# A change to a kernel

A Trainium2 kernel in raw Bass. Each change is traced through the code before it is run; then its result is given, and at the end why.

## The inputs

From the reference program:

~~~python
kernel_name = 'mk_dlrm_tower_d1_rec_r8_1d3df1'
~~~

The reference program's inputs, by name, type and shape:

~~~text
dense_ctx: float32 [1024, 16]
ids: int32 [1024, 39]
tbl_0: float32 [125000, 16]
tbl_1: float32 [125000, 16]
tbl_2: float32 [1000, 16]
tbl_3: float32 [1250, 16]
tbl_4: float32 [12500, 16]
tbl_5: float32 [1250, 16]
tbl_6: float32 [12500, 16]
tbl_7: float32 [12500, 16]
tbl_8: float32 [125000, 16]
tbl_9: float32 [125000, 16]
tbl_10: float32 [1000, 16]
tbl_11: float32 [125000, 16]
tbl_12: float32 [125000, 16]
tbl_13: float32 [1000, 16]
tbl_14: float32 [1250, 16]
tbl_15: float32 [125000, 16]
tbl_16: float32 [1000, 16]
tbl_17: float32 [1250, 16]
tbl_18: float32 [12500, 16]
tbl_19: float32 [12500, 16]
tbl_20: float32 [12500, 16]
tbl_21: float32 [1250, 16]
tbl_22: float32 [1250, 16]
tbl_23: float32 [1250, 16]
tbl_24: float32 [1250, 16]
tbl_25: float32 [12500, 16]
tbl_26: float32 [12500, 16]
tbl_27: float32 [12500, 16]
tbl_28: float32 [12500, 16]
tbl_29: float32 [1250, 16]
tbl_30: float32 [1000, 16]
tbl_31: float32 [1250, 16]
tbl_32: float32 [12500, 16]
tbl_33: float32 [1250, 16]
tbl_34: float32 [12500, 16]
tbl_35: float32 [1250, 16]
tbl_36: float32 [12500, 16]
tbl_37: float32 [12500, 16]
tbl_38: float32 [1000, 16]
W_top1: float32 [400, 512]
b_top1: float32 [512]
W_top2: float32 [512, 256]
b_top2: float32 [256]
W_top3: float32 [256, 1]
L0_rec_f0: float32 [1521, 128]
L0_rec_f1: float32 [4992, 128]
L0_rec_f2: float32 [4992, 128]
~~~

## The kernel

This version passes the check below. Parts that the changes do not touch are left out, as marked.

~~~python
import numpy as np
import concourse.bass as bass
from concourse import mybir
from concourse.alu_op_type import AluOpType as ALU
from contextlib import ExitStack
FP32 = mybir.dt.float32
F32R = mybir.dt.float32r
INT32 = mybir.dt.int32
ACT = mybir.ActivationFunctionType
AX = mybir.AxisListType
P = 128
B, F, D, M, DENSE = 1024, 39, 16, 128, 16
H1, H2 = 512, 256
GROUPS = B // P
TILES = D
TQ = 4
QUADS = TILES // TQ
COLS = TQ * P
ROT = F // 2 + 1
RPC = 3
CHUNKS = -(-ROT // RPC)
FPB = 4
BANKS = -(-F // FPB)
RING = 4
SLOTS = TILES * BANKS
ACT_BANKS = ((1, 4, 6, 9), (1, 4, 6, 9))
BLK = 8
NBLK = P // BLK
NARR = 8
FX = F + 1
ALL_QUADS = GROUPS * QUADS
HALF = D // 2
XW = RPC * F + 1
def bank_features(u):
    return range(FPB * u, min(F, FPB * u + FPB))
def features_of(act, i, u=BANKS):
    return sum(len(bank_features(k)) for k in range(u) if (k in ACT_BANKS[i % 2]) == act)
def features_before(act, i, u=0):
    return sum(features_of(act, k) for k in range(i)) + (features_of(act, i, u) if u else 0)
NA, ND = features_before(True, TILES), features_before(False, TILES)
SUMS = max(features_of(True, i) for i in range(2)) + 2
def halvings(n):
    steps, left = [], []
    while n > 1:
        steps.append((0, n // 2, n // 2))
        if n % 2:
            left.append(n - 1)
        n //= 2
    while len(left) > 1:
        steps.append((0, left.pop(), 1))
    return steps if left else steps[:-1], (left or [1])[0]
def steps_before(i):
    return sum(len(halvings(features_of(True, k) + 2)[0]) for k in range(i))
QSLOTS = TQ * BANKS
T_AT, XT_AT = -16, -14
Z_AT = [-4 + 4 * c for c in range(CHUNKS)]
HI_AT = [at + 2 for at in Z_AT]
LO_AT = [at + 3 for at in Z_AT]
L0_AT = [at + 9 for at in Z_AT]
X1H_AT, X1L_AT, S0_AT = L0_AT[-1] + 1, L0_AT[-1] + 2, L0_AT[-1] + 4
DT_SLOT = 18
P2_SLOT = [27 + 4 * t for t in range(NBLK)]
S2_SLOT, S2_PER_SLOT = 114, 2
MLP1_SLOT, MLP2_SLOT, MLP3_SLOT = 140, 148, 154
S0_COPY_SLOT = 149
XP0_AT = [XT_AT - QSLOTS + 1 + k for k in range(QUADS - 1)]
XP_SLOT = [94 + 4 * q for q in range(QUADS)]
GATHER_LAST, GATHER_FROM = 8, 11
GATHER_TILES = GATHER_LAST + TILES - GATHER_FROM
def rows_of(c):
    return F * min(RPC, ROT - RPC * c)
def slabs_of(c):
    return min(RPC, ROT - RPC * c)
def build(nc, ids, dense, tables, w0, w1, w2, wt1, bt1, wt2, bt2, wt3, c_ident, c_sel, c_mask, y):
    ctx = ExitStack()
    with ctx:
        def sb(name, shape, dt=FP32):
            return ctx.enter_context(nc.sbuf_tensor(name, shape, dt))
        def pb(name, shape):
            return ctx.enter_context(nc.psum_tensor(name, shape, FP32))
        def sem(name):
            return ctx.enter_context(nc.semaphore(name))
        ident = sb("ident", [P, P])
# ... lines 84 to 93 left out
        ids_all = sb("ids_all", [P, GROUPS, F], INT32)
        xg = sb("xg", [P, F * D])
        xp = sb("xp", [P, 2, D, XW])
        xt = sb("xt", [2 * F, COLS])
        x_rot = sb("x_rot", [RPC * F, CHUNKS, COLS])
        z_hi = sb("z_hi", [RPC * F, 2, COLS], F32R)
        z_lo = sb("z_lo", [RPC * F, 2, COLS], F32R)
        x1_hi = sb("x1_hi", [M, 2, COLS], F32R)
        x1_lo = sb("x1_lo", [M, 2, COLS], F32R)
# ... lines 103 to 106 left out
        p2 = sb("p2", [M, FX, P])
        s0_acc = sb("s0_acc", [M, P])
        s0_quad = sb("s0_quad", [M, P])
        s0_in = sb("s0_in", [M, P])
        s2_in = sb("s2_in", [M, P])
        dense_sb = sb("dense_sb", [P, DENSE])
        dense_t = sb("dense_t", [P, P])
        h1 = sb("h1", [P, H1 // P, P])
        h2 = sb("h2", [P, H2 // P, P])
        y_sb = sb("y_sb", [1, P])
        w1_stage = p2[:, 0:F, :].rearrange("g f m -> g (f m)")
        z0 = parts[0:RPC * F].rearrange("p a s m -> p (a s m)")[:, 0:CHUNKS * COLS].rearrange("p (c n) -> p c n", n=COLS)
        va, vb, vs = x2[0:RPC * F, 0:CHUNKS, :], x2[0:RPC * F, CHUNKS:2 * CHUNKS, :], x2r[0:RPC * F, 0:CHUNKS, :]
        w0_twice = nc.dram_tensor("w0_twice", (2, F, 2 * F, M), FP32).ap()
        xt_rows = nc.dram_tensor("xt_rows", (2 * F, COLS), FP32).ap()
        x0_rows = nc.dram_tensor("x0_rows", (P, D, FX), FP32).ap()
        u_ps = [pb(f"u_ps{i}", [P, FPB * M]) for i in range(RING)]
        a_ps = pb("a_ps", [P, COLS])
        z_ps = pb("z_ps", [P, COLS])
        x1_ps = pb("x1_ps", [M, COLS])
        post_ps = pb("post_ps", [P, 512])
# ... lines 128 to 135 left out
        dense_in = sem("dense_in")
        gathered = sem("gathered")
        x0_rows_in = sem("x0_rows_in")
        blk_in = sem("blk_in")
        rot_in = [sem(f"rot_in{c}") for c in range(CHUNKS)]
        x2r_in0 = [sem("x2r_in0")]
        x2r_in1 = [sem(f"x2r_in1_{n}") for n in range(NARR)]
        y_out = sem("y_out")
        xt_rows_in = sem("xt_rows_in")
        zeroed = sem("zeroed")
        blk_zeroed = sem("blk_zeroed")
        v_prep = sem("v_prep")
# ... lines 148 to 150 left out
        w1_bank_ready = sem("w1_bank_ready")
        w1_lo_ready = sem("w1_lo_ready")
        xp_ready = sem("xp_ready")
        xt_ready = sem("xt_ready")
        xt_copied = sem("xt_copied")
        z_ready = sem("z_ready")
        z_hi_ready = sem("z_hi_ready")
        z_lo_ready = sem("z_lo_ready")
        l0_done = sem("l0_done")
        x1_hi_ready = sem("x1_hi_ready")
        x1_lo_ready = sem("x1_lo_ready")
        s0_reduced = sem("s0_reduced")
        s0_added = sem("s0_added")
        s0_in_ready = sem("s0_in_ready")
        u_ready = sem("u_ready")
# ... lines 166 to 168 left out
        x2_ready = sem("x2_ready")
        p2_ready = sem("p2_ready")
        p2_copied = sem("p2_copied")
        s2_ready = sem("s2_ready")
        s2_copied = sem("s2_copied")
        dt_ready = sem("dt_ready")
# ... lines 175 to 178 left out
        h2_copied = sem("h2_copied")
        y_ready = sem("y_ready")
        y_copied = sem("y_copied")
        block = ctx.enter_context(nc.Block())
        def reach(eng, s, value):
            if value > 0:
                eng.wait_ge(s, value)
        def due(j, s, at):
            if (s - at) % QSLOTS:
                return None
            m = (s - at) // QSLOTS + 1
            n = j * QUADS + m
            if m < 0 or n >= ALL_QUADS:
                return None
            return n, m % QUADS, j + m // QUADS
        def chunk_due(j, s, ats):
            for c, at in enumerate(ats):
                if due(j, s, at):
                    return (c, *due(j, s, at))
            return None
        def before_group0():
            return range(min(T_AT, Z_AT[0]) - QSLOTS, 0)
        def by_vector(j, i):
            return j == GROUPS - 1 and i == TILES - 1
        def add_up(eng, j, i):
            s = parts[:, i % 2]
            eng.wait_ge(act_part, j * NA + features_before(True, i + 1))
            eng.wait_ge(dve_part, j * ND + features_before(False, i + 1))
            steps, left = halvings(features_of(True, i) + 2)
            done = j * steps_before(TILES) + steps_before(i)
            for n, (to, of, count) in enumerate(steps):
                if n:
                    eng.wait_ge(add_step, done + n)
                eng.tensor_tensor(s[:, to:to + count], s[:, to:to + count], s[:, of:of + count],
                                  ALU.add).then_inc(add_step, 1)
            eng.wait_ge(add_step, done + len(steps))
            if i == 0:
                reach(eng, x2r_in0[0], j * NBLK * 16)
            if i == TILES // 2:
                for arrived in x2r_in1:
                    reach(eng, arrived, j * NBLK // NARR * 16)
            eng.tensor_tensor(x2[:, i, :], s[:, 0, :], s[:, left, :], ALU.add).then_inc(x2_ready, 1)
        @block.sync
        def _(sp):
# ... lines 223 to 243 left out
                sp.dma_start(wt3_sb[:], wt3.rearrange("(k p) n -> p (k n)", p=P)).then_inc(mlp_in, 16)
                sp.dma_start(bt1_sb[:], bt1.rearrange("(k p) -> p k", p=P)).then_inc(mlp_in, 16)
                sp.dma_start(bt2_sb[:], bt2.rearrange("(k p) -> p k", p=P)).then_inc(mlp_in, 16)
            def rotate(n):
                sp.wait_ge(xt_copied, n + 1)
                reach(sp, z_ready, CHUNKS * n)
                sp.dma_start(xt_rows, xt[:]).then_inc(xt_rows_in, 16)
                sp.wait_ge(xt_rows_in, 16 * (n + 1))
                for c in range(CHUNKS):
                    stretches = bass.AP(tensor=xt_rows.tensor, offset=xt_rows.offset + RPC * c * COLS,
                                        ap=[[COLS, slabs_of(c)], [COLS, F], [1, COLS]])
                    sp.dma_start(x_rot[0:rows_of(c), c, :], stretches).then_inc(rot_in[c], 16)
            def regroup(half, arrived):
                rows = BLK * HALF
                for t in range(NBLK):
                    sp.dma_start(x2r[half * rows:(half + 1) * rows, t, :],
                                 x2[BLK * t:BLK * (t + 1), half * HALF:(half + 1) * HALF, :]
                                 ).then_inc(arrived[t * len(arrived) // NBLK], 16)
            def blocks(g):
                sp.wait_ge(xp_ready, QUADS * (g + 1))
                reach(sp, blk_in, BLK * 2 * 16 * g)
                sp.dma_start(x0_rows, xp[:, g % 2, :, XW - FX:XW]).then_inc(x0_rows_in, 16)
                sp.wait_ge(x0_rows_in, 16 * (g + 1))
                reach(sp, p2_ready, NBLK * g)
                for half in range(2):
                    for b in range(BLK):
                        row = (half * BLK + b) * HALF
                        sp.dma_start(blk[row:row + HALF, :, FX * b:FX * (b + 1)],
                                     x0_rows.rearrange("(t b) d f -> b d t f", b=BLK)[b, half * HALF:(half + 1) * HALF]
                                     ).then_inc(blk_in, 16)
            def store_y(g):
                sp.wait_ge(y_copied, g + 1)
                sp.dma_start(y[bass.ts(g, P), :].rearrange("b n -> n b"), y_sb[:]).then_inc(y_out, 16)
            def last_half(g):
                sp.wait_ge(x2_ready, (g + 1) * TILES)
                reach(sp, p2_ready, NBLK * g)
                regroup(1, x2r_in1)
            rotate(0)
            rotate(1)
            sp.wait_ge(blk_zeroed, 1)
            for j in range(GROUPS):
                if j > 0:
                    last_half(j - 1)
                if j > 1:
                    store_y(j - 2)
                if QUADS * j + 2 < ALL_QUADS:
                    rotate(QUADS * j + 2)
                reach(sp, dt_ready, j)
                sp.dma_start(dense_sb[:], dense[bass.ts(j, P), :]).then_inc(dense_in, 16)
                rotate(QUADS * j + 3)
                sp.wait_ge(x2_ready, j * TILES + TILES // 2)
                reach(sp, p2_ready, NBLK * j)
                regroup(0, x2r_in0)
                blocks(j)
                for m in (4, 5):
                    if QUADS * j + m < ALL_QUADS:
                        rotate(QUADS * j + m)
            last_half(GROUPS - 1)
            store_y(GROUPS - 2)
            store_y(GROUPS - 1)
            sp.wait_ge(y_out, 16 * GROUPS)
        @block.gpsimd
        def _(pool):
            def gathers(g, first, last):
                if first == 0:
                    reach(pool, xp_ready, QUADS * g)
                for f in range(first, last):
                    pool.indirect_dma_start(xg[:, D * f:D * (f + 1)], None, tables[f],
                                            bass.IndirectOffsetOnAxis(ap=ids_all[:, g, f:f + 1], axis=0)).then_inc(gathered, 16)
            def spread(n):
                return min(F, -(-F * n // GATHER_TILES))
            pool.wait_ge(ids0_in, 16)
            gathers(0, 0, F)
            pool.wait_ge(ids_in, 16)
            gathers(1, 0, spread(TILES - GATHER_FROM))
            pool.wait_ge(v_prep, CHUNKS + 2)
            for j in range(GROUPS):
                for i in range(TILES):
                    if i < GATHER_LAST and j + 1 < GROUPS:
                        n = i + TILES - GATHER_FROM
                        gathers(j + 1, spread(n), spread(n + 1))
                    if i >= GATHER_FROM and j + 2 < GROUPS:
                        n = i - GATHER_FROM
                        gathers(j + 2, spread(n), spread(n + 1))
                    if not by_vector(j, i):
                        add_up(pool, j, i)
        @block.tensor
        def _(pe):
            def transpose_x0(n, q, g):
                pe.wait_ge(xp_ready, n + 1)
                reach(pe, z_ready, CHUNKS * n)
                for r in range(TQ):
                    last = pe.transpose(a_ps[0:RPC * F, r * P:(r + 1) * P],
                                        xp[:, g % 2, q * TQ + r, 0:RPC * F], ident[:])
                last.then_inc(xt_ready, 1)
            def layer0(n, q, c):
                if c == 0:
                    reach(pe, x1_hi_ready, n)
                    reach(pe, x1_lo_ready, n)
                    reach(pe, s0_reduced, n)
                rows, k = rows_of(c), (CHUNKS * q + c) % 2
                if n == 0:
                    pe.wait_ge(z_ready, c + 1)
                    pe.matmul(x1_ps[:], vs[0:rows, c, :], z0[0:rows, c, :],
                              start=(c == 0), stop=(c == CHUNKS - 1)).then_inc(l0_done, 1)
                    return
                pe.wait_ge(z_hi_ready, CHUNKS * (n - 1) + c + 1)
                pe.wait_ge(z_lo_ready, CHUNKS * (n - 1) + c + 1)
                terms = ((v_hi, z_hi), (v_lo, z_hi), (v_hi, z_lo))
                for i, (v, zz) in enumerate(terms):
                    last = pe.matmul(x1_ps[:], v[0:rows, c, :], zz[0:rows, k, :],
                                     start=(c == 0 and i == 0), stop=(c == CHUNKS - 1 and i == 2))
                last.then_inc(l0_done, 1)
            def layer1(j, i, u):
# ... lines 358 to 375 left out
                for k, (x1, w) in enumerate(terms):
                    last = pe.matmul(out, x1[:, q % 2, r * P:(r + 1) * P], w[:, cols], start=(k == 0), stop=(k == 2))
                last.then_inc(u_ready, 1)
            def post(g, s, banks=(post_ps,)):
                if s == DT_SLOT:
                    pe.wait_ge(dense_in, 16 * (g + 1))
                    pe.matmul(post_ps[0:DENSE, 384:512], dense_sb[:], ident[:], start=True, stop=True).then_inc(dt_ready, 1)
                if s in P2_SLOT:
                    t = P2_SLOT.index(s)
                    if t == 0:
                        pe.wait_ge(x2r_in0[0], NBLK * 16 * (g + 1))
                        pe.wait_ge(blk_in, BLK * 2 * 16 * (g + 1))
                        pe.wait_ge(dt_copied, g + 1)
# ... lines 389 to 392 left out
                    pe.matmul(banks[t % len(banks)][:, 0:BLK * FX], x2r[:, t, :], blk[:, t, :],
                              start=True, stop=True).then_inc(p2_ready, 1)
                first = (s - S2_SLOT) * S2_PER_SLOT
                if 0 <= first < F:
                    if first == 0:
                        pe.wait_ge(p2_copied, NBLK * (g + 1))
                    for f in range(first, min(F, first + S2_PER_SLOT)):
                        last = pe.matmul(post_ps[:, 0:P], w2_sb[:, f, :], p2[:, f, :], start=(f == 0), stop=(f == F - 1))
                    if f == F - 1:
                        last.then_inc(s2_ready, 1)
                if MLP1_SLOT <= s < MLP1_SLOT + H1 // P:
                    n = s - MLP1_SLOT
# ... lines 405 to 420 left out
                if s == MLP3_SLOT:
                    pe.wait_ge(h2_copied, (g + 1) * (H2 // P))
                    for k in range(H2 // P):
                        last = pe.matmul(post_ps[0:1, 0:P], wt3_sb[:, k:k + 1], h2[:, k, :],
                                         start=(k == 0), stop=(k == H2 // P - 1))
                    last.then_inc(y_ready, 1)
            def ahead(j, s):
                if due(j, s, T_AT):
                    transpose_x0(*due(j, s, T_AT))
                if chunk_due(j, s, L0_AT):
                    c, n, q, _ = chunk_due(j, s, L0_AT)
                    layer0(n, q, c)
            pe.wait_ge(ident_in, 16)
            pe.wait_ge(v_prep, CHUNKS + 2)
            for s in before_group0():
                ahead(0, s)
            pe.wait_ge(v_hi_ready, 1)
            pe.wait_ge(v_lo_ready, 1)
            pe.wait_ge(w1_hi_ready, BANKS)
            pe.wait_ge(w1_lo_ready, BANKS)
            pe.wait_ge(w2_in, 16)
            pe.wait_ge(mlp_in, 16 * 6)
# ... lines 443 to 453 left out
        @block.scalar
        def _(act):
            act.dma_start(w1_stage, w1.rearrange("(f g) m -> g f m", g=M)).then_inc(w1_in, 16)
            def permute_x0(g, q):
                act.wait_ge(gathered, 16 * F * (g + 1))
                reach(act, xt_ready, QUADS * (g - 1))
                reach(act, dve_part, ND * (g - 1))
                reach(act, act_part, NA * (g - 1))
                reach(act, x0_rows_in, 16 * (g - 1))
                act.activation(xp[:, g % 2, TQ * q:TQ * (q + 1), 0:RPC * F].rearrange("p d (r f) -> p d r f", f=F),
                               xg[:].rearrange("p (f d) -> p d f", d=D)[:, TQ * q:TQ * (q + 1), :].unsqueeze(2).broadcast_to([P, TQ, RPC, F]),
                               ACT.Copy).then_inc(xp_ready, 1)
            def ahead(j, s):
                if due(j, s, XT_AT):
                    n, q, _ = due(j, s, XT_AT)
                    act.wait_ge(xt_ready, n + 1)
                    reach(act, xt_rows_in, 16 * n)
                    act.activation(xt[:], a_ps[0:2 * F, :], ACT.Copy).then_inc(xt_copied, 1)
                if chunk_due(j, s, HI_AT) and chunk_due(j, s, HI_AT)[1] > 0:
                    c, n, q, _ = chunk_due(j, s, HI_AT)
                    rows, k = rows_of(c), (CHUNKS * q + c) % 2
                    act.wait_ge(z_ready, CHUNKS * n + c + 1)
                    reach(act, l0_done, CHUNKS * n + c - 1)
                    act.activation(z_hi[0:rows, k, :], z_ps[0:rows, :], ACT.Copy).then_inc(z_hi_ready, 1)
                if due(j, s, X1H_AT):
                    n, q, _ = due(j, s, X1H_AT)
                    act.wait_ge(l0_done, CHUNKS * (n + 1))
                    reach(act, u_ready, QSLOTS * (n - 1))
                    act.activation(x1_hi[:, q % 2, :], x1_ps[:], ACT.Copy).then_inc(x1_hi_ready, 1)
            def post(g, s, banks=(post_ps,)):
                if s == DT_SLOT + 1:
                    act.wait_ge(dt_ready, g + 1)
                    act.activation(dense_t[0:DENSE, :], post_ps[0:DENSE, 384:512], ACT.Copy).then_inc(dt_copied, 1)
                for t in range(NBLK):
                    if s == P2_SLOT[t] + 1:
                        act.wait_ge(p2_ready, NBLK * g + t + 1)
                        act.activation(p2[:, :, BLK * t:BLK * (t + 1)],
                                       banks[t % len(banks)][:, 0:BLK * FX].rearrange("p (b f) -> p f b", f=FX),
                                       ACT.Copy).then_inc(p2_copied, 1)
                if s == S2_SLOT + F // S2_PER_SLOT + 1:
                    act.wait_ge(s2_ready, g + 1)
                    act.activation(s2_in[:], post_ps[:, 0:P], ACT.Copy).then_inc(s2_copied, 1)
                if s == MLP1_SLOT + H1 // P:
                    act.wait_ge(h1_ready, g + 1)
                    for n in range(H1 // P):
                        act.activation(h1[:, n, :], post_ps[:, n * P:(n + 1) * P], ACT.Relu,
                                       bias=bt1_sb[:, n:n + 1]).then_inc(h1_copied, 1)
                if s == MLP2_SLOT + H2 // P:
                    act.wait_ge(h2_ready, g + 1)
                    for n in range(H2 // P):
                        act.activation(h2[:, n, :], post_ps[:, n * P:(n + 1) * P], ACT.Relu,
                                       bias=bt2_sb[:, n:n + 1]).then_inc(h2_copied, 1)
                if s == MLP3_SLOT + 1:
                    act.wait_ge(y_ready, g + 1)
                    reach(act, y_out, 16 * g)
                    act.activation(y_sb[:], post_ps[0:1, 0:P], ACT.Copy).then_inc(y_copied, 1)
# ... lines 510 to 517 left out
            for c in range(CHUNKS):
                last = act.activation(v_hi[0:rows_of(c), c, :], vs[0:rows_of(c), c, :], ACT.Copy)
            last.then_inc(v_hi_ready, 1)
            permute_x0(0, 0)
            for s in before_group0():
                ahead(0, s)
                if s in XP0_AT:
                    permute_x0(0, XP0_AT.index(s) + 1)
            act.wait_ge(w1_lo_ready, BANKS)
            act.wait_ge(mlp_in, 16 * 6)
            for j in range(GROUPS):
                act.wait_ge(xp_ready, QUADS * (j + 1))
                for s in range(SLOTS):
                    i, u = divmod(s, BANKS)
                    if u in ACT_BANKS[i % 2]:
# ... lines 533 to 535 left out
                        for k, f in enumerate(bank_features(u)):
                            act.activation(parts[:, i % 2, features_of(True, i, u) + k, :],
                                           u_ps[s % RING][:, k * M:(k + 1) * M], ACT.Copy,
                                           scale=xp[:, j % 2, i, f:f + 1]).then_inc(act_part, 1)
                    if s in XP_SLOT and j + 1 < GROUPS:
                        permute_x0(j + 1, XP_SLOT.index(s))
                    ahead(j, s)
                    if j > 0:
                        post(j - 1, s)
            for s in range(SLOTS):
                post(GROUPS - 1, s, (post_ps, *u_ps[0:3]))
        @block.vector
        def _(dve):
            def ahead(j, s):
                if chunk_due(j, s, LO_AT) and chunk_due(j, s, LO_AT)[1] > 0:
                    c, n, q, _ = chunk_due(j, s, LO_AT)
                    rows, k = rows_of(c), (CHUNKS * q + c) % 2
                    dve.wait_ge(z_hi_ready, CHUNKS * (n - 1) + c + 1)
                    reach(dve, l0_done, CHUNKS * n + c - 1)
                    dve.tensor_tensor(z_lo[0:rows, k, :], z_ps[0:rows, :], z_hi[0:rows, k, :].bitcast(FP32),
                                      ALU.subtract).then_inc(z_lo_ready, 1)
                if chunk_due(j, s, Z_AT):
                    c, n, q, _ = chunk_due(j, s, Z_AT)
                    rows = rows_of(c)
                    if c == 0:
                        dve.wait_ge(xt_copied, n + 1)
                    dve.wait_ge(rot_in[c], 16 * (n + 1))
                    reach(dve, z_lo_ready, CHUNKS * (n - 1) + c)
                    dve.tensor_tensor(z0[0:rows, c, :] if n == 0 else z_ps[0:rows, :], a_ps[0:rows, :], x_rot[0:rows, c, :],
                                      ALU.mult).then_inc(z_ready, 1)
                if due(j, s, X1L_AT):
                    n, q, _ = due(j, s, X1L_AT)
                    dve.wait_ge(x1_hi_ready, n + 1)
                    reach(dve, u_ready, QSLOTS * (n - 1))
                    dve.tensor_tensor(x1_lo[:, q % 2, :], x1_ps[:], x1_hi[:, q % 2, :].bitcast(FP32),
                                      ALU.subtract).then_inc(x1_lo_ready, 1)
                if due(j, s, S0_AT):
                    n, q, g = due(j, s, S0_AT)
                    reach(dve, s0_added, n)
                    if q == 0:
                        reach(dve, s0_in_ready, g)
                    dve.tensor_reduce(s0_acc[:] if q == 0 else s0_quad[:], x1_ps[:].rearrange("m (d b) -> m b d", b=P),
                                      AX.X, ALU.add).then_inc(s0_reduced, 1)
                    dve.wait_ge(s0_reduced, n + 1)
                    if q == 0:
                        dve.nop().then_inc(s0_added, 1)
                    else:
                        dve.tensor_tensor(s0_acc[:], s0_acc[:], s0_quad[:], ALU.add).then_inc(s0_added, 1)
            dve.memset(xp[:, :, :, XW - 1:XW], 1.0).then_inc(zeroed, 1)
            dve.memset(dense_t[:], 0.0).then_inc(zeroed, 1)
            dve.memset(wt1_sb[:, 3, :], 0.0).then_inc(zeroed, 1)
# ... lines 587 to 600 left out
            for c in range(CHUNKS):
                last = dve.tensor_tensor(v_lo[0:rows_of(c), c, :], vs[0:rows_of(c), c, :],
                                         v_hi[0:rows_of(c), c, :].bitcast(FP32), ALU.subtract)
            last.then_inc(v_lo_ready, 1)
            for s in before_group0():
                ahead(0, s)
            for j in range(GROUPS):
                dve.wait_ge(xp_ready, QUADS * (j + 1))
                for s in range(SLOTS):
                    i, u = divmod(s, BANKS)
                    if u not in ACT_BANKS[i % 2]:
# ... lines 612 to 639 left out
def kernel(**inputs):
# ... lines 641 to 644 left out
    def given(name, a):
        a = np.ascontiguousarray(a)
        arrays[name] = a
        return nc.dram_tensor(name, a.shape, mybir.dt.from_np(a.dtype), kind="ExternalInput").ap()
    ids = given("ids", inputs["ids"])
    dense = given("dense_ctx", inputs["dense_ctx"])
# ... lines 651 to 657 left out
    y = nc.dram_tensor("y", (B, 1), FP32, kind="ExternalOutput").ap()
# ... lines 659 to 662 left out
~~~

## The check

Each version is built for the chip and then run in the instruction-level simulator with its race detector on. The run must end, and the outputs must be finite and agree with the reference within bounds. A version can fail by a data race, a semaphore race, a deadlock, NaN or inf, wrong values, a read of memory that it has not written, or a refusal by the build. The simulator fills memory that was never written with NaN and refuses most reads of bytes that still belong to an earlier tile. The race detector takes semaphore waits and drains, with what follows from them, as order. Queue order serves between TensorE's matmuls and transposes, except in the row-tile case below; on another engine it does not order a compute instruction's write after an earlier compute instruction's read, whatever the distance. It also counts as data races, when nothing orders them, two engines on one PSUM bank and 32-partition quadrant, reads included; two matmuls from different row tiles of one tiling mode into one bank and quadrant; and two Pool instructions in which different Q7 cores both read or both write the same 16 partitions, the cores being counted from each operand's start partition. A wait on an engine's compute instruction covers its earlier compute instructions. Most reads of SBUF or PSUM bytes last written under another tensor's name are refused, padding included.

## Change 1, to the kernel above

~~~diff
--- before.py
+++ after.py
@@ -27,6 +27,7 @@
 BLK = 8
 NBLK = P // BLK
 NARR = 8
+XR_ACT, XR_DVE = (2, 4, 6), (0, 1, 3, 5)
 FX = F + 1
 ALL_QUADS = GROUPS * QUADS
 HALF = D // 2
@@ -52,20 +53,21 @@
 def steps_before(i):
     return sum(len(halvings(features_of(True, k) + 2)[0]) for k in range(i))
 QSLOTS = TQ * BANKS
-T_AT, XT_AT = -16, -14
+A_AT = -10
 Z_AT = [-4 + 4 * c for c in range(CHUNKS)]
-HI_AT = [at + 2 for at in Z_AT]
-LO_AT = [at + 3 for at in Z_AT]
-L0_AT = [at + 9 for at in Z_AT]
-X1H_AT, X1L_AT, S0_AT = L0_AT[-1] + 1, L0_AT[-1] + 2, L0_AT[-1] + 4
+Z1_AT = [5 + 3 * c for c in range(CHUNKS)]
+HI, LO, L0 = 2, 3, 9
+X1H_AT, X1L_AT, S0_AT = Z_AT[-1] + L0 + 1, Z_AT[-1] + L0 + 2, Z_AT[-1] + L0 + 4
 DT_SLOT = 18
 P2_SLOT = [27 + 4 * t for t in range(NBLK)]
 S2_SLOT, S2_PER_SLOT = 114, 2
 MLP1_SLOT, MLP2_SLOT, MLP3_SLOT = 140, 148, 154
 S0_COPY_SLOT = 149
-XP0_AT = [XT_AT - QSLOTS + 1 + k for k in range(QUADS - 1)]
-XP_SLOT = [94 + 4 * q for q in range(QUADS)]
-GATHER_LAST, GATHER_FROM = 8, 11
+XP_SLOT = [82 + 4 * q for q in range(QUADS)]
+XP_T_SLOT = (93, 99, 158, SLOTS + 2)
+XT_AFTER = 2
+LAST_HALF_SLOT, Y_SLOT, DENSE_SLOT, HALF_SLOT, BLOCKS_SLOT = 11, 15, 16, 96, 112
+GATHER_LAST, GATHER_FROM = 7, 10
 GATHER_TILES = GATHER_LAST + TILES - GATHER_FROM
 def rows_of(c):
     return F * min(RPC, ROT - RPC * c)
@@ -94,7 +96,7 @@
         ids_all = sb("ids_all", [P, GROUPS, F], INT32)
         xg = sb("xg", [P, F * D])
         xp = sb("xp", [P, 2, D, XW])
-        xt = sb("xt", [2 * F, COLS])
+        xt = sb("xt", [RPC * F, 2, COLS])
         x_rot = sb("x_rot", [RPC * F, CHUNKS, COLS])
         z_hi = sb("z_hi", [RPC * F, 2, COLS], F32R)
         z_lo = sb("z_lo", [RPC * F, 2, COLS], F32R)
@@ -111,14 +113,14 @@
         s2_in = sb("s2_in", [M, P])
         dense_sb = sb("dense_sb", [P, DENSE])
         dense_t = sb("dense_t", [P, P])
-        h1 = sb("h1", [P, H1 // P, P])
-        h2 = sb("h2", [P, H2 // P, P])
+        h1, h2 = p2[:, 0:H1 // P, :], p2[:, H1 // P:H1 // P + H2 // P, :]
         y_sb = sb("y_sb", [1, P])
         w1_stage = p2[:, 0:F, :].rearrange("g f m -> g (f m)")
         z0 = parts[0:RPC * F].rearrange("p a s m -> p (a s m)")[:, 0:CHUNKS * COLS].rearrange("p (c n) -> p c n", n=COLS)
+        xr = p2[:].rearrange("g f m -> g (f m)")[:, 0:CHUNKS * TQ * RPC * F].rearrange("g (c d p) -> g c d p", c=CHUNKS, d=TQ)
         va, vb, vs = x2[0:RPC * F, 0:CHUNKS, :], x2[0:RPC * F, CHUNKS:2 * CHUNKS, :], x2r[0:RPC * F, 0:CHUNKS, :]
         w0_twice = nc.dram_tensor("w0_twice", (2, F, 2 * F, M), FP32).ap()
-        xt_rows = nc.dram_tensor("xt_rows", (2 * F, COLS), FP32).ap()
+        xt_rows = nc.dram_tensor("xt_rows", (2 * QUADS, 2 * F, COLS), FP32).ap()
         x0_rows = nc.dram_tensor("x0_rows", (P, D, FX), FP32).ap()
         u_ps = [pb(f"u_ps{i}", [P, FPB * M]) for i in range(RING)]
         a_ps = pb("a_ps", [P, COLS])
@@ -141,7 +143,6 @@
         x2r_in0 = [sem("x2r_in0")]
         x2r_in1 = [sem(f"x2r_in1_{n}") for n in range(NARR)]
         y_out = sem("y_out")
-        xt_rows_in = sem("xt_rows_in")
         zeroed = sem("zeroed")
         blk_zeroed = sem("blk_zeroed")
         v_prep = sem("v_prep")
@@ -151,6 +152,12 @@
         w1_bank_ready = sem("w1_bank_ready")
         w1_lo_ready = sem("w1_lo_ready")
         xp_ready = sem("xp_ready")
+        xp0_ready = sem("xp0_ready")
+        xt_rows_in = [sem(f"xt_rows_in{k}") for k in range(2)]
+        xr_act = sem("xr_act")
+        xr_dve = sem("xr_dve")
+        rot0_ready = sem("rot0_ready")
+        a_ready = sem("a_ready")
         xt_ready = sem("xt_ready")
         xt_copied = sem("xt_copied")
         z_ready = sem("z_ready")
@@ -179,27 +186,44 @@
         h2_copied = sem("h2_copied")
         y_ready = sem("y_ready")
         y_copied = sem("y_copied")
+        first_banks = (*u_ps, z_ps)
         block = ctx.enter_context(nc.Block())
         def reach(eng, s, value):
             if value > 0:
                 eng.wait_ge(s, value)
-        def due(j, s, at):
-            if (s - at) % QSLOTS:
-                return None
-            m = (s - at) // QSLOTS + 1
-            n = j * QUADS + m
-            if m < 0 or n >= ALL_QUADS:
-                return None
-            return n, m % QUADS, j + m // QUADS
-        def chunk_due(j, s, ats):
-            for c, at in enumerate(ats):
-                if due(j, s, at):
-                    return (c, *due(j, s, at))
+        def due(j, s, at, at1=None):
+            for m in range(QUADS + 2):
+                n = j * QUADS + m
+                slot = (m - 1) * QSLOTS + (at1 if n == 1 and at1 is not None else at)
+                if s == slot and 0 < n < ALL_QUADS:
+                    return n, m % QUADS, j + m // QUADS
             return None
-        def before_group0():
-            return range(min(T_AT, Z_AT[0]) - QSLOTS, 0)
+        def chunk_due(j, s, later):
+            for c in range(CHUNKS):
+                if due(j, s, Z_AT[c] + later, Z1_AT[c] + later):
+                    return (c, *due(j, s, Z_AT[c] + later, Z1_AT[c] + later))
+            return None
+        def next_x0(j, s, later):
+            for q, slot in enumerate(XP_T_SLOT):
+                g = j + 1 - (slot + later) // SLOTS
+                if s == (slot + later) % SLOTS and g < GROUPS and QUADS * g + q >= QUADS - 1:
+                    return QUADS * g + q
+            return None
+        def xp_is_ready(eng, g, quads=QUADS):
+            eng.wait_ge(xp_ready, 1 + QUADS * (g - 1) + quads if g else 1)
+            if g == 0 and quads > 1:
+                eng.wait_ge(xp0_ready, quads - 1)
         def by_vector(j, i):
             return j == GROUPS - 1 and i == TILES - 1
+        def permute_x0(copy, g, q):
+            return copy(xp[:, g % 2, TQ * q:TQ * (q + 1), 0:RPC * F].rearrange("p d (r f) -> p d r f", f=F),
+                        xg[:].rearrange("p (f d) -> p d f", d=D)[:, TQ * q:TQ * (q + 1), :].unsqueeze(2)
+                        .broadcast_to([P, TQ, RPC, F]))
+        def rotate_x0(copy, c):
+            first = xp[:, 0, 0:TQ, RPC * c:RPC * c + F]
+            stretches = bass.AP(tensor=first.tensor, offset=first.offset,
+                                ap=[first.ap[0], first.ap[1], [1, slabs_of(c)], first.ap[2]])
+            return copy(xr[:, c, :, 0:rows_of(c)].rearrange("p d (k f) -> p d k f", f=F), stretches)
         def add_up(eng, j, i):
             s = parts[:, i % 2]
             eng.wait_ge(act_part, j * NA + features_before(True, i + 1))
@@ -244,15 +268,18 @@
                 sp.dma_start(wt3_sb[:], wt3.rearrange("(k p) n -> p (k n)", p=P)).then_inc(mlp_in, 16)
                 sp.dma_start(bt1_sb[:], bt1.rearrange("(k p) -> p k", p=P)).then_inc(mlp_in, 16)
                 sp.dma_start(bt2_sb[:], bt2.rearrange("(k p) -> p k", p=P)).then_inc(mlp_in, 16)
-            def rotate(n):
+            def store_xt(n):
                 sp.wait_ge(xt_copied, n + 1)
-                reach(sp, z_ready, CHUNKS * n)
-                sp.dma_start(xt_rows, xt[:]).then_inc(xt_rows_in, 16)
-                sp.wait_ge(xt_rows_in, 16 * (n + 1))
-                for c in range(CHUNKS):
-                    stretches = bass.AP(tensor=xt_rows.tensor, offset=xt_rows.offset + RPC * c * COLS,
-                                        ap=[[COLS, slabs_of(c)], [COLS, F], [1, COLS]])
-                    sp.dma_start(x_rot[0:rows_of(c), c, :], stretches).then_inc(rot_in[c], 16)
+                reach(sp, z_ready, CHUNKS * (n - 2 * QUADS + 1))
+                sp.dma_start(xt_rows[n % (2 * QUADS)], xt[0:2 * F, n % 2, :]).then_inc(xt_rows_in[n % 2], 16)
+            def rotate(n, c):
+                sp.wait_ge(xt_rows_in[n % 2], 16 * ((n + 1) // 2))
+                if n > 1:
+                    sp.wait_ge(z_ready, CHUNKS * (n - 1) + c + 1)
+                rows = xt_rows[n % (2 * QUADS)]
+                stretches = bass.AP(tensor=rows.tensor, offset=rows.offset + RPC * c * COLS,
+                                    ap=[[COLS, slabs_of(c)], [COLS, F], [1, COLS]])
+                sp.dma_start(x_rot[0:rows_of(c), c, :], stretches).then_inc(rot_in[c], 16)
             def regroup(half, arrived):
                 rows = BLK * HALF
                 for t in range(NBLK):
@@ -260,7 +287,7 @@
                                  x2[BLK * t:BLK * (t + 1), half * HALF:(half + 1) * HALF, :]
                                  ).then_inc(arrived[t * len(arrived) // NBLK], 16)
             def blocks(g):
-                sp.wait_ge(xp_ready, QUADS * (g + 1))
+                xp_is_ready(sp, g)
                 reach(sp, blk_in, BLK * 2 * 16 * g)
                 sp.dma_start(x0_rows, xp[:, g % 2, :, XW - FX:XW]).then_inc(x0_rows_in, 16)
                 sp.wait_ge(x0_rows_in, 16 * (g + 1))
@@ -278,26 +305,32 @@
                 sp.wait_ge(x2_ready, (g + 1) * TILES)
                 reach(sp, p2_ready, NBLK * g)
                 regroup(1, x2r_in1)
-            rotate(0)
-            rotate(1)
+            store_xt(1)
+            for c in range(CHUNKS):
+                rotate(1, c)
+            store_xt(2)
             sp.wait_ge(blk_zeroed, 1)
             for j in range(GROUPS):
-                if j > 0:
-                    last_half(j - 1)
-                if j > 1:
-                    store_y(j - 2)
-                if QUADS * j + 2 < ALL_QUADS:
-                    rotate(QUADS * j + 2)
-                reach(sp, dt_ready, j)
-                sp.dma_start(dense_sb[:], dense[bass.ts(j, P), :]).then_inc(dense_in, 16)
-                rotate(QUADS * j + 3)
-                sp.wait_ge(x2_ready, j * TILES + TILES // 2)
-                reach(sp, p2_ready, NBLK * j)
-                regroup(0, x2r_in0)
-                blocks(j)
-                for m in (4, 5):
-                    if QUADS * j + m < ALL_QUADS:
-                        rotate(QUADS * j + m)
+                for s in range(SLOTS):
+                    if s == LAST_HALF_SLOT and j > 0:
+                        last_half(j - 1)
+                    if s == Y_SLOT and j > 1:
+                        store_y(j - 2)
+                    if s == DENSE_SLOT:
+                        reach(sp, dt_ready, j)
+                        sp.dma_start(dense_sb[:], dense[bass.ts(j, P), :]).then_inc(dense_in, 16)
+                    if s == HALF_SLOT:
+                        sp.wait_ge(x2_ready, j * TILES + TILES // 2)
+                        reach(sp, p2_ready, NBLK * j)
+                        regroup(0, x2r_in0)
+                    if s == BLOCKS_SLOT:
+                        blocks(j)
+                    if next_x0(j, s, XT_AFTER):
+                        store_xt(next_x0(j, s, XT_AFTER))
+                    if chunk_due(j, s, 0):
+                        c, n, q, _ = chunk_due(j, s, 0)
+                        if n + 1 < ALL_QUADS:
+                            rotate(n + 1, c)
             last_half(GROUPS - 1)
             store_y(GROUPS - 2)
             store_y(GROUPS - 1)
@@ -305,8 +338,8 @@
         @block.gpsimd
         def _(pool):
             def gathers(g, first, last):
-                if first == 0:
-                    reach(pool, xp_ready, QUADS * g)
+                if first == 0 and g > 0:
+                    xp_is_ready(pool, g - 1)
                 for f in range(first, last):
                     pool.indirect_dma_start(xg[:, D * f:D * (f + 1)], None, tables[f],
                                             bass.IndirectOffsetOnAxis(ap=ids_all[:, g, f:f + 1], axis=0)).then_inc(gathered, 16)
@@ -314,6 +347,9 @@
                 return min(F, -(-F * n // GATHER_TILES))
             pool.wait_ge(ids0_in, 16)
             gathers(0, 0, F)
+            pool.wait_ge(gathered, 16 * F)
+            for q in range(1, QUADS):
+                permute_x0(pool.tensor_copy, 0, q).then_inc(xp0_ready, 1)
             pool.wait_ge(ids_in, 16)
             gathers(1, 0, spread(TILES - GATHER_FROM))
             pool.wait_ge(v_prep, CHUNKS + 2)
@@ -329,13 +365,30 @@
                         add_up(pool, j, i)
         @block.tensor
         def _(pe):
-            def transpose_x0(n, q, g):
-                pe.wait_ge(xp_ready, n + 1)
-                reach(pe, z_ready, CHUNKS * n)
+            def transpose_x0(n):
+                g, q = divmod(n, QUADS)
+                xp_is_ready(pe, g, q + 1)
+                if n > 1:
+                    pe.wait_ge(xt_copied, n)
+                if q == 0:
+                    reach(pe, p2_copied, NBLK * (g - 1))
+                if q > 1:
+                    reach(pe, y_copied, g - 1)
+                out = post_ps if n else a_ps
                 for r in range(TQ):
-                    last = pe.transpose(a_ps[0:RPC * F, r * P:(r + 1) * P],
-                                        xp[:, g % 2, q * TQ + r, 0:RPC * F], ident[:])
+                    last = pe.transpose(out[0:RPC * F, r * P:(r + 1) * P], xp[:, g % 2, q * TQ + r, 0:RPC * F], ident[:])
                 last.then_inc(xt_ready, 1)
+            def transpose_rotated(c):
+                if c in XR_ACT:
+                    pe.wait_ge(xr_act, XR_ACT.index(c) + 1)
+                else:
+                    pe.wait_ge(xr_dve, XR_DVE.index(c) + 1)
+                if c >= len(first_banks):
+                    pe.wait_ge(z_ready, c - len(first_banks) + 1)
+                rows = rows_of(c)
+                for r in range(TQ):
+                    last = pe.transpose(first_banks[c % len(first_banks)][0:rows, r * P:(r + 1) * P], xr[:, c, r, 0:rows], ident[:])
+                last.then_inc(rot0_ready, 1)
             def layer0(n, q, c):
                 if c == 0:
                     reach(pe, x1_hi_ready, n)
@@ -379,6 +432,7 @@
             def post(g, s, banks=(post_ps,)):
                 if s == DT_SLOT:
                     pe.wait_ge(dense_in, 16 * (g + 1))
+                    pe.wait_ge(xt_copied, QUADS * min(g + 2, GROUPS))
                     pe.matmul(post_ps[0:DENSE, 384:512], dense_sb[:], ident[:], start=True, stop=True).then_inc(dt_ready, 1)
                 if s in P2_SLOT:
                     t = P2_SLOT.index(s)
@@ -396,6 +450,7 @@
                 if 0 <= first < F:
                     if first == 0:
                         pe.wait_ge(p2_copied, NBLK * (g + 1))
+                        reach(pe, xt_copied, min(QUADS * (g + 2) + 2, ALL_QUADS))
                     for f in range(first, min(F, first + S2_PER_SLOT)):
                         last = pe.matmul(post_ps[:, 0:P], w2_sb[:, f, :], p2[:, f, :], start=(f == 0), stop=(f == F - 1))
                     if f == F - 1:
@@ -425,15 +480,23 @@
                                          start=(k == 0), stop=(k == H2 // P - 1))
                     last.then_inc(y_ready, 1)
             def ahead(j, s):
-                if due(j, s, T_AT):
-                    transpose_x0(*due(j, s, T_AT))
-                if chunk_due(j, s, L0_AT):
-                    c, n, q, _ = chunk_due(j, s, L0_AT)
+                if next_x0(j, s, 0):
+                    transpose_x0(next_x0(j, s, 0))
+                if chunk_due(j, s, L0):
+                    c, n, q, _ = chunk_due(j, s, L0)
                     layer0(n, q, c)
             pe.wait_ge(ident_in, 16)
             pe.wait_ge(v_prep, CHUNKS + 2)
-            for s in before_group0():
-                ahead(0, s)
+            pe.wait_ge(w1_lo_ready, BANKS)
+            transpose_x0(0)
+            for c in range(CHUNKS + 2):
+                if c < CHUNKS:
+                    transpose_rotated(c)
+                if c >= 2:
+                    layer0(0, 0, c - 2)
+                if c == 2:
+                    transpose_x0(1)
+            transpose_x0(2)
             pe.wait_ge(v_hi_ready, 1)
             pe.wait_ge(v_lo_ready, 1)
             pe.wait_ge(w1_hi_ready, BANKS)
@@ -454,32 +517,41 @@
         @block.scalar
         def _(act):
             act.dma_start(w1_stage, w1.rearrange("(f g) m -> g f m", g=M)).then_inc(w1_in, 16)
-            def permute_x0(g, q):
+            def permute(g, q):
                 act.wait_ge(gathered, 16 * F * (g + 1))
                 reach(act, xt_ready, QUADS * (g - 1))
                 reach(act, dve_part, ND * (g - 1))
                 reach(act, act_part, NA * (g - 1))
                 reach(act, x0_rows_in, 16 * (g - 1))
-                act.activation(xp[:, g % 2, TQ * q:TQ * (q + 1), 0:RPC * F].rearrange("p d (r f) -> p d r f", f=F),
-                               xg[:].rearrange("p (f d) -> p d f", d=D)[:, TQ * q:TQ * (q + 1), :].unsqueeze(2).broadcast_to([P, TQ, RPC, F]),
-                               ACT.Copy).then_inc(xp_ready, 1)
+                permute_x0(lambda out, x: act.activation(out, x, ACT.Copy), g, q).then_inc(xp_ready, 1)
+            def copy_xt(n):
+                act.wait_ge(xt_ready, n + 1)
+                reach(act, a_ready, n - 2)
+                if n == 2:
+                    act.wait_ge(z_ready, CHUNKS)
+                reach(act, xt_rows_in[n % 2], 16 * ((n - 1) // 2))
+                act.activation(xt[:, n % 2, :], (post_ps if n else a_ps)[0:RPC * F, :], ACT.Copy).then_inc(xt_copied, 1)
+            def stand_by(n):
+                act.wait_ge(xt_copied, n + 1)
+                act.wait_ge(z_ready, CHUNKS * n)
+                act.activation(a_ps[0:RPC * F, :], xt[:, n % 2, :], ACT.Copy).then_inc(a_ready, 1)
+            def x1_high(n):
+                act.wait_ge(l0_done, CHUNKS * (n + 1))
+                reach(act, u_ready, QSLOTS * (n - 1))
+                act.activation(x1_hi[:, n % 2, :], x1_ps[:], ACT.Copy).then_inc(x1_hi_ready, 1)
             def ahead(j, s):
-                if due(j, s, XT_AT):
-                    n, q, _ = due(j, s, XT_AT)
-                    act.wait_ge(xt_ready, n + 1)
-                    reach(act, xt_rows_in, 16 * n)
-                    act.activation(xt[:], a_ps[0:2 * F, :], ACT.Copy).then_inc(xt_copied, 1)
-                if chunk_due(j, s, HI_AT) and chunk_due(j, s, HI_AT)[1] > 0:
-                    c, n, q, _ = chunk_due(j, s, HI_AT)
+                if next_x0(j, s, XT_AFTER):
+                    copy_xt(next_x0(j, s, XT_AFTER))
+                if due(j, s, A_AT, 0) and due(j, s, A_AT, 0)[0] > 1:
+                    stand_by(due(j, s, A_AT, 0)[0])
+                if chunk_due(j, s, HI):
+                    c, n, q, _ = chunk_due(j, s, HI)
                     rows, k = rows_of(c), (CHUNKS * q + c) % 2
                     act.wait_ge(z_ready, CHUNKS * n + c + 1)
                     reach(act, l0_done, CHUNKS * n + c - 1)
                     act.activation(z_hi[0:rows, k, :], z_ps[0:rows, :], ACT.Copy).then_inc(z_hi_ready, 1)
                 if due(j, s, X1H_AT):
-                    n, q, _ = due(j, s, X1H_AT)
-                    act.wait_ge(l0_done, CHUNKS * (n + 1))
-                    reach(act, u_ready, QSLOTS * (n - 1))
-                    act.activation(x1_hi[:, q % 2, :], x1_ps[:], ACT.Copy).then_inc(x1_hi_ready, 1)
+                    x1_high(due(j, s, X1H_AT)[0])
             def post(g, s, banks=(post_ps,)):
                 if s == DT_SLOT + 1:
                     act.wait_ge(dt_ready, g + 1)
@@ -518,15 +590,22 @@
             for c in range(CHUNKS):
                 last = act.activation(v_hi[0:rows_of(c), c, :], vs[0:rows_of(c), c, :], ACT.Copy)
             last.then_inc(v_hi_ready, 1)
-            permute_x0(0, 0)
-            for s in before_group0():
-                ahead(0, s)
-                if s in XP0_AT:
-                    permute_x0(0, XP0_AT.index(s) + 1)
+            permute(0, 0)
             act.wait_ge(w1_lo_ready, BANKS)
+            act.wait_ge(xp_ready, 1)
+            for c in XR_ACT[:2]:
+                rotate_x0(lambda out, x: act.activation(out, x, ACT.Copy), c).then_inc(xr_act, 1)
+                if c == XR_ACT[0]:
+                    copy_xt(0)
+            copy_xt(1)
+            for c in XR_ACT[2:]:
+                rotate_x0(lambda out, x: act.activation(out, x, ACT.Copy), c).then_inc(xr_act, 1)
+            stand_by(1)
+            x1_high(0)
+            copy_xt(2)
             act.wait_ge(mlp_in, 16 * 6)
             for j in range(GROUPS):
-                act.wait_ge(xp_ready, QUADS * (j + 1))
+                xp_is_ready(act, j)
                 for s in range(SLOTS):
                     i, u = divmod(s, BANKS)
                     if u in ACT_BANKS[i % 2]:
@@ -538,7 +617,7 @@
                                            u_ps[s % RING][:, k * M:(k + 1) * M], ACT.Copy,
                                            scale=xp[:, j % 2, i, f:f + 1]).then_inc(act_part, 1)
                     if s in XP_SLOT and j + 1 < GROUPS:
-                        permute_x0(j + 1, XP_SLOT.index(s))
+                        permute(j + 1, XP_SLOT.index(s))
                     ahead(j, s)
                     if j > 0:
                         post(j - 1, s)
@@ -547,40 +626,48 @@
         @block.vector
         def _(dve):
             def ahead(j, s):
-                if chunk_due(j, s, LO_AT) and chunk_due(j, s, LO_AT)[1] > 0:
-                    c, n, q, _ = chunk_due(j, s, LO_AT)
+                if chunk_due(j, s, LO):
+                    c, n, q, _ = chunk_due(j, s, LO)
                     rows, k = rows_of(c), (CHUNKS * q + c) % 2
                     dve.wait_ge(z_hi_ready, CHUNKS * (n - 1) + c + 1)
                     reach(dve, l0_done, CHUNKS * n + c - 1)
                     dve.tensor_tensor(z_lo[0:rows, k, :], z_ps[0:rows, :], z_hi[0:rows, k, :].bitcast(FP32),
                                       ALU.subtract).then_inc(z_lo_ready, 1)
-                if chunk_due(j, s, Z_AT):
-                    c, n, q, _ = chunk_due(j, s, Z_AT)
+                if chunk_due(j, s, 0):
+                    c, n, q, _ = chunk_due(j, s, 0)
                     rows = rows_of(c)
                     if c == 0:
-                        dve.wait_ge(xt_copied, n + 1)
-                    dve.wait_ge(rot_in[c], 16 * (n + 1))
+                        dve.wait_ge(a_ready, n)
+                    dve.wait_ge(rot_in[c], 16 * n)
                     reach(dve, z_lo_ready, CHUNKS * (n - 1) + c)
-                    dve.tensor_tensor(z0[0:rows, c, :] if n == 0 else z_ps[0:rows, :], a_ps[0:rows, :], x_rot[0:rows, c, :],
-                                      ALU.mult).then_inc(z_ready, 1)
+                    dve.tensor_tensor(z_ps[0:rows, :], a_ps[0:rows, :], x_rot[0:rows, c, :], ALU.mult).then_inc(z_ready, 1)
                 if due(j, s, X1L_AT):
-                    n, q, _ = due(j, s, X1L_AT)
-                    dve.wait_ge(x1_hi_ready, n + 1)
-                    reach(dve, u_ready, QSLOTS * (n - 1))
-                    dve.tensor_tensor(x1_lo[:, q % 2, :], x1_ps[:], x1_hi[:, q % 2, :].bitcast(FP32),
-                                      ALU.subtract).then_inc(x1_lo_ready, 1)
+                    x1_low(due(j, s, X1L_AT)[0])
                 if due(j, s, S0_AT):
-                    n, q, g = due(j, s, S0_AT)
-                    reach(dve, s0_added, n)
-                    if q == 0:
-                        reach(dve, s0_in_ready, g)
-                    dve.tensor_reduce(s0_acc[:] if q == 0 else s0_quad[:], x1_ps[:].rearrange("m (d b) -> m b d", b=P),
-                                      AX.X, ALU.add).then_inc(s0_reduced, 1)
-                    dve.wait_ge(s0_reduced, n + 1)
-                    if q == 0:
-                        dve.nop().then_inc(s0_added, 1)
-                    else:
-                        dve.tensor_tensor(s0_acc[:], s0_acc[:], s0_quad[:], ALU.add).then_inc(s0_added, 1)
+                    sum_x1(due(j, s, S0_AT)[0])
+            def x1_low(n):
+                dve.wait_ge(x1_hi_ready, n + 1)
+                reach(dve, u_ready, QSLOTS * (n - 1))
+                dve.tensor_tensor(x1_lo[:, n % 2, :], x1_ps[:], x1_hi[:, n % 2, :].bitcast(FP32),
+                                  ALU.subtract).then_inc(x1_lo_ready, 1)
+            def sum_x1(n):
+                g, q = divmod(n, QUADS)
+                reach(dve, s0_added, n)
+                if q == 0:
+                    reach(dve, s0_in_ready, g)
+                dve.tensor_reduce(s0_acc[:] if q == 0 else s0_quad[:], x1_ps[:].rearrange("m (d b) -> m b d", b=P),
+                                  AX.X, ALU.add).then_inc(s0_reduced, 1)
+                dve.wait_ge(s0_reduced, n + 1)
+                if q == 0:
+                    dve.nop().then_inc(s0_added, 1)
+                else:
+                    dve.tensor_tensor(s0_acc[:], s0_acc[:], s0_quad[:], ALU.add).then_inc(s0_added, 1)
+            def first_product(c):
+                rows = rows_of(c)
+                dve.wait_ge(xt_copied, 1)
+                dve.wait_ge(rot0_ready, c + 1)
+                dve.tensor_tensor(z0[0:rows, c, :], first_banks[c % len(first_banks)][0:rows, :], xt[0:rows, 0, :],
+                                  ALU.mult).then_inc(z_ready, 1)
             dve.memset(xp[:, :, :, XW - 1:XW], 1.0).then_inc(zeroed, 1)
             dve.memset(dense_t[:], 0.0).then_inc(zeroed, 1)
             dve.memset(wt1_sb[:, 3, :], 0.0).then_inc(zeroed, 1)
@@ -602,10 +689,18 @@
                 last = dve.tensor_tensor(v_lo[0:rows_of(c), c, :], vs[0:rows_of(c), c, :],
                                          v_hi[0:rows_of(c), c, :].bitcast(FP32), ALU.subtract)
             last.then_inc(v_lo_ready, 1)
-            for s in before_group0():
-                ahead(0, s)
+            dve.wait_ge(w1_lo_ready, BANKS)
+            dve.wait_ge(xp_ready, 1)
+            for c in XR_DVE[:2]:
+                rotate_x0(dve.tensor_copy, c).then_inc(xr_dve, 1)
+            for c in range(CHUNKS):
+                if c < len(XR_DVE) - 2:
+                    rotate_x0(dve.tensor_copy, XR_DVE[c + 2]).then_inc(xr_dve, 1)
+                first_product(c)
+            x1_low(0)
+            sum_x1(0)
             for j in range(GROUPS):
-                dve.wait_ge(xp_ready, QUADS * (j + 1))
+                xp_is_ready(dve, j)
                 for s in range(SLOTS):
                     i, u = divmod(s, BANKS)
                     if u not in ACT_BANKS[i % 2]:
~~~

### Trace

1. Hunks in the diff's order.
   - Constants: XR_ACT and XR_DVE, A_AT=-10, Z1_AT=5..23, HI/LO/L0=2/3/9, XP_SLOT from 82, XP_T_SLOT, XT_AFTER=2, the SP slots, and GATHER_LAST/FROM=7/10.
   - Buffers: xt becomes [117, 2, 512]; h1, h2 and xr become views of p2; DRAM xt_rows has 8 slabs.
   - Semaphores: xt_rows_in becomes two; xp0_ready, xr_act, xr_dve, rot0_ready and a_ready are new.
   - Helpers: due, chunk_due, next_x0, xp_is_ready, permute_x0, rotate_x0.
   - SP: rotate is split into store_xt and rotate(n, c), placed by slot.
   - Pool: copies quads 1 to 3 of group 0 and has new gather slots.
   - PE: transposes go to post_ps (n=0 to a_ps), transpose_rotated uses u_ps and z_ps, and post has two new waits.
   - Act: permute, copy_xt, stand_by and x1_high.
   - DVE: x1_low, sum_x1 and first_product.

2. Shapes. F=39, CHUNKS=7, QUADS=4, QSLOTS=40, SLOTS=160, ALL_QUADS=32. xr takes 7·4·117=3276 of the 5120 elements of p2. `rotate_x0` reads columns up to 18+1+38=57, below 117, in four dims. Per partition, xt grows by 2 KiB and h1 plus h2 give back 3 KiB, so space shrinks.

3. Does xr overwrite w1_stage while it is still read? Act and DVE both wait on `w1_lo_ready, BANKS` before rotating. The preparation code is left out, so only those waits can be stated. Later p2 writes on Act wait on p2_ready from PE, which covers the xr transposes.

4. h1 in p2[:, 0:4] is written after h1_ready, which follows the S2 matmuls on PE. The next p2 copy waits for a later p2_ready, which covers the MLP reads. No open access remains.

5. Pool's copies. `pool.wait_ge(gathered, 16 * F)` precedes them, both operands are SBUF, and the column memset to 1.0 lies outside 0:117. gathers(1, ...) calls xp_is_ready(pool, 0), that is xp_ready 1 and xp0_ready 3, so xg is free before it is refilled.

6. Do the prologue's banks collide? first_banks is u_ps0..3 and z_ps. Chunks 5 and 6 reuse u_ps0 and u_ps1 after z_ready 1 and 2. layer0(0, 0, 6) waits z_ready 7 before any u_ps reuse. transpose_x0(1) uses post_ps, and transpose_x0(2) waits xt_copied 2. stand_by(1) writes a_ps after xt_copied 2 and z_ready 7. These are ordered.

7. Can the prologue hang? Act order: chunk 2, copy_xt(0), chunk 4, copy_xt(1), chunk 6. PE needs xr_act 1 at c=2, issues transpose_x0(1) there, and needs xr_act 2 at c=4, which comes before copy_xt(1). xr_act 3 at c=6 follows copy_xt(1), whose transpose was issued at c=2. It proceeds.

8. xt buffers. copy_xt(n) needs a_ready n-2. For n=4j+2 at slot 0, stand_by(4j) ran at slot 110 of the previous group. For n=4j+4 at slot 95, stand_by(4j+2) ran at slot 30. Store counts: before an even n, stores 2..n-2 number (n-2)/2, which equals (n-1)//2. The counts match.

9. Quad 1 has special slots: Z 5..23, layer 0 at 14..32, but X1H at 30. Act at slot 30 waits l0_done 14, which PE reaches at slot 32. The visible inputs of that layer 0 are z_hi at slot 25 and z_lo at slot 26, and u_ps ring slot 32 reuses slot 28. No cycle follows from the visible lines; layer1 is left out.

10. Does SP store each quad before it rotates it? Stores come from `next_x0(j, s, XT_AFTER)`. With j=0:
    - q=0: slot 95, n=4.
    - q=1: slot 101, n=5.
    - q=2: 158+2=160, so g=0, s=0, n=2, refused by `>= QUADS - 1`.
    - q=3: 164, so g=0, s=4, n=3.

    With `store_xt(1)` and `store_xt(2)` ahead of the loop, group 0 stores 1, 2, 3, 4, 5. Quad 6 is stored at j=1, s=0.

11. Rotations at j=0 come from `chunk_due(j, s, 0)` with `rotate(n + 1, c)`. n=1 at slots 5..23 rotates 2, stored. n=2 at 36..60 rotates 3, stored at slot 4. n=3 at 76..100 rotates 4: chunks 0 to 4 fall at slots 76, 80, 84, 88 and 92, yet store 4 is at slot 95. That is already suspicious.

12. Recheck for n=3. m=3 gives slot (3-1)·40-4=76, c=0, and `0 < n < ALL_QUADS` holds. SP calls rotate(4, 0), whose first line is `sp.wait_ge(xt_rows_in[n % 2], 16 * ((n + 1) // 2))`, that is xt_rows_in[0] ≥ 32. Even stores issued by then: only store 2, giving 16. Store 4 is issued by the same SP queue at slot 95, after this wait. No other engine increments xt_rows_in. SP therefore stops at j=0, slot 76.

13. Is a different instance able to free it? No: the instruction stream of SP is in order, and the next increment sits behind the wait. The same pattern would recur at slot 156, where rotate(6, 0) wants 48 with stores 2 and 4 giving 32. The removed code issued the store and its rotation in one function, so this order could not arise.

14. Consequences. rot_in[0] stays at 48 (rotations 1, 2, 3). DVE's product for n=4 at slot 116 waits for 64. x2r and blk are also never filled, since HALF_SLOT=96 lies behind slot 76. DVE, then PE and Act, stop.

15. Remaining places. post_ps: transpose 4 waits xt_copied 4, and its p2_copied reach is 0 at g=1. DT waits xt_copied 4(g+2), already copied by slot 4 of that group; S2 waits for 4(g+2)+2, copied by slot 101. xt_rows reuse waits z_ready 7(n-7). x_rot writes wait for the product that read that chunk. Nothing visible fails earlier.

16. Weighing. The SP wait on its own later store is certain on every schedule and met in group 0. No earlier race or unwritten read was found in the printed lines. The forecast is a hang.

Verdict before the run: it deadlocks (chance of passing: 3 in 100).

### Result

The version deadlocked.

~~~text
DeadlockException: Deadlock detected!
simulate(): machine quiescent with 35 timeline(s) still parked — deadlock:
  core 0 I-11664: parked on SemWait { wait: SyncWait { sync_type: semaphore, id: 147, ant_name: Some("z_ready"), wait_mode: sem_ge_imm, wait_value: Some(29), wait_reg: None }, receive_overhead_ns: 4 }
  core 0 I-139: parked on SemWait { wait: SyncWait { sync_type: semaphore, id: 139, ant_name: Some("xt_rows_in0"), wait_mode: sem_ge_imm, wait_value: Some(32), wait_reg: None }, receive_overhead_ns: 0 }
  core 0 I-16216: parked on SemWait { wait: SyncWait { sync_type: semaphore, id: 112, ant_name: Some("rot_in0"), wait_mode: sem_ge_imm, wait_value: Some(64), wait_reg: None }, receive_overhead_ns: 11 }
  core 0 I-1676: parked on SemWait { wait: SyncWait { sync_type: semaphore, id: 157, ant_name: Some("act_part"), wait_mode: sem_ge_imm, wait_value: Some(180), wait_reg: None }, receive_overhead_ns: 8 }
  core 0 I-4405: parked on SemWait { wait: SyncWait { sync_type: semaphore, id: 158, ant_name: Some("dve_part"), wait_mode: sem_ge_imm, wait_value: Some(284), wait_reg: None }, receive_overhead_ns: 29 }
[cut]
~~~

## Trying a fix

Step 12 found this fault: I-139, parked on xt_rows_in0 at 32, is the wait of `rotate(4, 0)` at slot 76, ahead of store 4 at slot 95. I-16216 on rot_in0 at 64 and I-11664 on z_ready at 29 follow for quad 4. Quad 6 repeats it. Rotations must come at least 19 slots later.

~~~diff
--- before.py
+++ after.py
@@ -67,4 +67,5 @@
 XP_T_SLOT = (93, 99, 158, SLOTS + 2)
 XT_AFTER = 2
+ROTATE_AFTER = 20
 LAST_HALF_SLOT, Y_SLOT, DENSE_SLOT, HALF_SLOT, BLOCKS_SLOT = 11, 15, 16, 96, 112
 GATHER_LAST, GATHER_FROM = 7, 10
@@ -328,6 +329,6 @@
                     if next_x0(j, s, XT_AFTER):
                         store_xt(next_x0(j, s, XT_AFTER))
-                    if chunk_due(j, s, 0):
-                        c, n, q, _ = chunk_due(j, s, 0)
+                    if chunk_due(j, s, ROTATE_AFTER):
+                        c, n, q, _ = chunk_due(j, s, ROTATE_AFTER)
                         if n + 1 < ALL_QUADS:
                             rotate(n + 1, c)
~~~

Rotation 4 moves to slots 96 to 120, after store 4 at 95 and before its products at 116 to 140; rotation 6 starts at slot 16, after its store at slot 0. Rotation 2 runs at 25 to 43 against products at 36 to 60. Chunk 6 crossing the group end is found by m=0, so counts hold. The wait on dt_ready now precedes `rotate(6, 0)`, but needs no later rotation. Left-out lines and a hidden race remain the risk. Chance of passing: 72 in 100.

The patched version passed the check.

The pass confirms that no rotation's wait now stands ahead of a store that it needs, and it shows no hidden second fault in the simulator; the patched version was not run on a chip. The patch cures the fault, but moves every rotation in the loop 20 slots later, halving the usual lead of 40 slots over the product. "Rotations must come at least 19 slots later" holds for a uniform shift with the stores left in place: only chunk 0 of quad 4, and likewise of quads 8, 12 and so on to 28, needs 19, while quad 6's needs 4.

## Why change 1 failed

The deciding rule is from the code: an engine cannot pass a wait whose count needs an increment that the same engine issues later. Before the change, one function issued the store and then its loads, which kept the two in order whatever the slot. A chip would hang too; the Trainium skill gives unsatisfiable semaphore waits as a cause of hangs.

The trace in hindsight. The forecast was right, and by the real cause. Step 12 decided it, and step 14 named the semaphore on which DVE then stopped. Steps 3 and 9 rested partly on left-out preparation and layer1 lines. The pass of the patched version, with those lines unchanged, settles their doubts for the check. No second fault was named. The recurrence in step 13 is the same fault; the failing run stopped before reaching it, and the repair moves that rotation as well.

To carry over. When a change splits a store and its dependent load into separately scheduled slots on one engine, compute both slots for every phase of the period, and check that each store is issued before the wait that counts it.
